# A change to a kernel

A Trainium2 kernel in Tile for eight cores. Each change is traced through the code before it is run; then its result is given, and at the end why.

## The inputs

From the reference program:

~~~python
kernel_name = 'mk_decoder_postln_d1_seqx_r8_ecb255'
~~~

The reference program's inputs, by name, type and shape, before any split over the cores:

~~~text
x: bfloat16 [8, 128, 256]
ctx_2048: bfloat16 [8, 128, 256]
L0_attn_Wq: bfloat16 [2048, 256]
L0_attn_Wk: bfloat16 [512, 256]
L0_attn_Wv: bfloat16 [512, 256]
L0_attn_Wo: bfloat16 [256, 2048]
L0_xattn_ssm_kernel: bfloat16 [16, 256]
L0_xattn_D: bfloat16 [16]
L0_ffn_W_gate: bfloat16 [16, 256]
L0_ffn_W_qkv: bfloat16 [768, 256]
~~~

## The kernel

This version passes the check below. Lines that stand in the diff are not repeated here, as marked.

~~~python
import numpy as np
# ... lines 2 to 7 stand in the diff
F32R = mybir.dt.float32r
U32 = mybir.dt.uint32
A = mybir.AluOpType
AF = mybir.ActivationFunctionType
X = mybir.AxisListType.X
ALL = [list(range(8))]
MASKED = -1e30
def input_shard_spec():
    chip = ("core_a", "core_b", "hbm")
    grp = ("core_b", "hbm")
    return {
        "x": ("core_a", None, None),
        "ctx_2048": (None, chip, None),
        "L0_attn_Wq": (grp, None),
        "L0_attn_Wk": (grp, None),
        "L0_attn_Wv": (grp, None),
        "L0_attn_Wo": (None, grp),
        "L0_xattn_ssm_kernel": (chip, None),
        "L0_xattn_D": (chip,),
    }
PERM = np.array([R * 16 + hl * 8 + i for hl in range(2) for R in range(8) for i in range(8)])
def _tables():
    inv = 1.0 / 10000.0 ** (np.arange(0, 128, 2, dtype=np.float32) / np.float32(128))
    fr = np.arange(128, dtype=np.float32)[:, None] * inv[None, :].astype(np.float32)
    C = np.repeat(np.cos(fr), 2, -1).T.astype(np.float32)
    S = np.repeat(np.sin(fr), 2, -1).T.astype(np.float32)
    sc = np.float32(128.0 ** -0.5)
    Cq = C * sc
    Sq = np.concatenate([S[64:], -S[:64]], 0) * sc
    Sk = np.concatenate([-S[:64], S[64:]], 0)
    return np.stack([Cq[:, PERM], Sq[:, PERM], C, Sk], 1).astype(np.float32)
def _consts():
    bf = ml_dtypes.bfloat16
    eye = np.eye(128, dtype=np.float32)
    ii = PERM
    mS = np.where(np.arange(128)[:, None] >= ii[None, :], 0.0, MASKED)
    em = np.zeros((128, 4, 128), np.float32)
    for r in range(4):
        for c in range(4):
# ... lines 47 to 53 stand in the diff
            sel[h * 8:(h + 1) * 8, jj, h * 8 + j] = 1.0
# ... lines 55 to 113 stand in the diff
        nc.sync.dma_start(out=wqkv[:], in_=ins["L0_ffn_W_qkv"][:, :].rearrange("(c p) e -> p c e", p=128))
        wg = sb.tile([16, 256], BF, name="wg")
# ... lines 116 to 433 stand in the diff
            inc = cc.remote_dma_broadcast_einops(every[:], fin[:], remote_sem=recv, repeat="R p f -> S p R f")
            cc.wait_inc(recv, inc, acquire=[every[:]])
        nc.sync.dma_start(out=out[:, :, :].rearrange("r p f -> p r f"), in_=every[:])
~~~

## The check

Each version is built for the chip and then run in the instruction-level simulator with its race detector on. The run must end, and the outputs must be finite and agree with the reference within bounds. A version can fail by a data race, a semaphore race, a deadlock, NaN or inf, wrong values, a read of memory that it has not written, or a refusal by the build. The simulator fills memory that was never written with NaN and refuses most reads of bytes that still belong to an earlier tile. Tile gives a tile its slot at its first write; tiles of one tag take their slots in the order in which the code first writes them, while other ready work may be reordered; a deadlock over slots is found when the kernel is built. The race detector takes semaphore waits and drains, with what follows from them, as order. Queue order serves between TensorE's matmuls and transposes, except in the row-tile case below; on another engine it does not order a compute instruction's write after an earlier compute instruction's read, whatever the distance. It also counts as data races, when nothing orders them, two engines on one PSUM bank and 32-partition quadrant, reads included; two matmuls from different row tiles of one tiling mode into one bank and quadrant; and two Pool instructions in which different Q7 cores both read or both write the same 16 partitions, the cores being counted from each operand's start partition. A wait on an engine's compute instruction covers its earlier compute instructions. Most reads of SBUF or PSUM bytes last written under another tensor's name are refused, padding included.

## Change 1, to the kernel above

~~~diff
--- before.py
+++ after.py
@@ -2,6 +2,7 @@
 import ml_dtypes
 import concourse.bass as bass
 from concourse import mybir
+from concourse.libnrt import get_dma_mask_from_physical, logical_to_physical_core_id
 BF = mybir.dt.bfloat16
 F16 = mybir.dt.float16
 F32 = mybir.dt.float32
@@ -47,7 +48,8 @@
             em[32 * r + c, c, :] = -1.0
     perm = np.zeros((128, 128), np.float32)
     perm[PERM, np.arange(128)] = 1.0
-    sel = np.zeros((128, 8, 128), np.float32)
+    sel = np.zeros((128, 9, 128), np.float32)
+    sel[:, 8] = eye
     for jj in range(8):
         j = 2 * (jj % 4) + jj // 4
         for h in range(16):
@@ -55,59 +57,81 @@
     first = np.concatenate([eye, eye, eye[::-1], perm], 1).astype(bf)
     late = np.concatenate([mS, mS.T, em.reshape(128, 512), perm.T], 1).astype(bf)
     return first, late, sel
+N_ENG = 8
+def _engines(mask, n):
+    picked = 0
+    for e in range(16):
+        if mask >> e & 1 and n:
+            picked |= 1 << e
+            n -= 1
+    assert n == 0
+    return picked
+def _route(arm, rank):
+    logical = arm.logical - arm.logical % 8 + rank
+    phys = logical_to_physical_core_id(logical, arm.node_id_4, trn_type="TRN2")
+    assert phys // 8 == int(arm) % 128 // 8
+    mask = _engines(get_dma_mask_from_physical(int(arm) % 128, phys), N_ENG)
+    return dict(pid=phys % 8, routing_id=arm.pa.rid, dma_engine_mask=mask)
 def kernel(tc, ins, outs):
     nc = tc.nc
     out = outs[0]
     xs = ins["x"]
     pid = nc.sync.partition_id()
+    V, S, G, T = nc.vector, nc.scalar, nc.gpsimd, nc.tensor
     first, late, sel = _consts()
-    t_rope = nc.inline_tensor(_tables(), name="c_rope")
-    t_first = nc.inline_tensor(np.ascontiguousarray(first), name="c_first")
+    rope_np = _tables()
+    t_ropek = nc.inline_tensor(np.ascontiguousarray(rope_np[:, 2:4]), name="c_ropek")
+    t_ropeq = nc.inline_tensor(np.ascontiguousarray(rope_np[:, 0:2]), name="c_ropeq")
+    t_first = nc.inline_tensor(np.ascontiguousarray(first[:, 0:256]), name="c_first")
+    t_second = nc.inline_tensor(np.ascontiguousarray(first[:, 256:512]), name="c_second")
     t_late = nc.inline_tensor(np.ascontiguousarray(late), name="c_late")
     t_sel = nc.inline_tensor(sel, name="c_sel")
-    par = np.zeros((8, 128, 2), np.float32)
-    for r in range(8):
-        par[r, :, r // 4] = 1.0
-    t_par = nc.inline_tensor(par, name="c_par")
     kpad = nc.dram_tensor("kpad", [2, 384], BF)
     with tc.sbuf_pool(name="sb", bufs=1) as sb, tc.sbuf_pool(name="wk", bufs=2) as wk, \
-            tc.psum_pool(name="ps", bufs=1) as pp:
+            tc.psum_pool(name="ps", bufs=1) as pp, \
+            tc.manual_schedule(engines={mybir.EngineType.PE, mybir.EngineType.DVE,
+                                        mybir.EngineType.Activation, mybir.EngineType.Pool,
+                                        mybir.EngineType.SP}):
         def ps(tag, shape, dt=F32):
-            bufs = {"q": 2, "s": 2, "t": 1, "o": 1, "y": 1, "c": 1}[tag]
+            bufs = {"q": 2, "s": 2, "t": 1, "o": 1, "y": 1, "c": 1, "d": 1}[tag]
             return pp.tile(shape, dt, name="p_" + tag, tag=tag, bufs=bufs)
         zk = sb.tile([2, 128], BF, name="zk")
-        nc.vector.memset(zk[:], 0.0)
+        V.memset(zk[:], 0.0)
         dum = sb.tile([128, 1], F32, name="dum")
-        nc.vector.memset(dum[:], 0.0)
+        V.memset(dum[:], 0.0)
+        wz = sb.tile([128, 256], BF, name="wz")
+        V.memset(wz[:], 0.0)
         dum2 = sb.tile([128, 1], F32, name="dum2")
-        nhalf = sb.tile([128, 1], F32, name="nhalf")
-        nc.gpsimd.memset(nhalf[:], -0.5)
-        iota = sb.tile([128, 16], F32, name="iota")
-        nc.gpsimd.iota(iota[:], pattern=[[1, 16]], base=0, channel_multiplier=0, allow_small_or_imprecise_dtypes=True)
-        k1st = sb.tile([128, 4, 128], BF, name="k1st")
-        nc.scalar.dma_start(out=k1st[:], in_=t_first[:].rearrange("p (a b) -> p a b", b=128))
+        pd = ps("d", [128, 256])
+        def warm(n):
+            for _ in range(n):
+                T.matmul(pd[:], lhsT=wz[:, 0:128], rhs=wz[:], start=True, stop=True)
+        warm(12)
         xt = sb.tile([128, 4, 256], BF, name="xt")
         nc.sync.dma_start(out=xt[:], in_=xs[:, :, :].rearrange("b p e -> p b e"))
-        nc.gpsimd.dma_start(out=kpad[:, 128:384], in_=ins["L0_xattn_ssm_kernel"][:, :])
-        nc.gpsimd.dma_start(out=kpad[:, 0:128], in_=zk[:])
+        k1st = sb.tile([128, 2, 128], BF, name="k1st")
+        S.dma_start(out=k1st[:], in_=t_first[:].rearrange("p (a b) -> p a b", b=128))
         wkv = sb.tile([128, 2, 256], BF, name="wkv")
-        nc.scalar.dma_start(out=wkv[:, 0], in_=ins["L0_attn_Wk"][:, :])
+        nc.sync.dma_start(out=wkv[:, 0], in_=ins["L0_attn_Wk"][:, :])
+        ropek = sb.tile([128, 2, 128], F32, name="ropek")
+        S.dma_start(out=ropek[:], in_=t_ropek[:])
         wq = sb.tile([128, 4, 256], BF, name="wq")
         nc.sync.dma_start(out=wq[:], in_=ins["L0_attn_Wq"][:, :].rearrange("(h p) e -> p h e", p=128))
-        nc.scalar.dma_start(out=wkv[:, 1], in_=ins["L0_attn_Wv"][:, :])
+        ropeq = sb.tile([128, 2, 128], F32, name="ropeq")
+        nc.sync.dma_start(out=ropeq[:], in_=t_ropeq[:])
         cx = sb.tile([128, 256], BF, name="cx")
-        nc.scalar.dma_start(out=cx[:], in_=ins["ctx_2048"][:, :, :].rearrange("b r e -> (b r) e"))
-        nc.scalar.activation(dum2[:], dum[:], AF.Exp)
-        rope = sb.tile([128, 4, 128], F32, name="rope")
-        nc.sync.dma_start(out=rope[:], in_=t_rope[:])
+        nc.sync.dma_start(out=cx[:], in_=ins["ctx_2048"][:, :, :].rearrange("b r e -> (b r) e"))
+        nc.sync.dma_start(out=wkv[:, 1], in_=ins["L0_attn_Wv"][:, :])
+        nc.sync.dma_start(out=kpad[:, 128:384], in_=ins["L0_xattn_ssm_kernel"][:, :])
+        nc.sync.dma_start(out=kpad[:, 0:128], in_=zk[:])
+        k2nd = sb.tile([128, 2, 128], BF, name="k2nd")
+        nc.sync.dma_start(out=k2nd[:], in_=t_second[:].rearrange("p (a b) -> p a b", b=128))
         wo = sb.tile([128, 2, 512], BF, name="wo")
         nc.sync.dma_start(out=wo[:], in_=ins["L0_attn_Wo"][:, :].rearrange("(c p) e -> p c e", p=128))
         tb = sb.tile([128, 2, 256], BF, name="tb")
         nc.sync.dma_start(out=tb[:], in_=bass.AP(kpad[:, :].tensor, 1, [[1, 128], [384, 2], [1, 256]]))
         dsb = sb.tile([128, 2], BF, name="dsb")
         nc.sync.dma_start(out=dsb[:], in_=ins["L0_xattn_D"][:].unsqueeze(0).broadcast_to([128, 2]))
-        parf = sb.tile([128, 2], F32, name="parf")
-        nc.sync.dma_start(out=parf[:], in_=t_par[bass.ds(pid, 1), :, :].rearrange("o p t -> (o p) t"))
         xown = sb.tile([128, 256], BF, name="xown")
         nc.sync.dma_start(out=xown[:], in_=xs[bass.ds(pid % 4, 1), :, :].rearrange("o p e -> (o p) e"))
         wqkv = sb.tile([128, 6, 256], BF, name="wqkv")
@@ -116,318 +140,426 @@
         nc.sync.dma_start(out=wg[:], in_=ins["L0_ffn_W_gate"][:, :])
         klate = sb.tile([128, 7, 128], BF, name="klate")
         nc.sync.dma_start(out=klate[:], in_=t_late[:].rearrange("p (a b) -> p a b", b=128))
-        sel_t = sb.tile([128, 8, 128], F32R, name="sel_t")
-        nc.sync.dma_start(out=sel_t[:].bitcast(F32), in_=t_sel[:])
+        sel_t = sb.tile([128, 9, 128], F32, name="sel_t")
+        nc.sync.dma_start(out=sel_t[:], in_=t_sel[:])
+        S.activation(dum2[:], dum[:], AF.Exp)
+        nhalf = sb.tile([128, 1], F32, name="nhalf")
+        G.memset(nhalf[:], -0.5)
+        iota = sb.tile([128, 16], U32, name="iota")
+        G.iota(iota[:], pattern=[[1, 16]], base=0, channel_multiplier=0)
+        wq32 = sb.tile([128, 2, 16, 32], BF, name="wq32")
+        G.memset(wq32[:], 0.0)
+        ks = sb.tile([128, 4, 32], F16, name="ks")
+        G.memset(ks[:], 0.0)
+        vs = sb.tile([128, 17], F16, name="vs")
+        G.memset(vs[:], 1.0)
+        m32 = sb.tile([128, 4, 32], F32, name="m32")
+        G.memset(m32[:], 0.0)
         idb = k1st[:, 0]
-        idsw = k1st[:, 0:2].rearrange("p a b -> p (a b)")[:, 0:192]
-        flip = k1st[:, 2]
-        permT = k1st[:, 3]
+        idsw = k1st[:].rearrange("p a b -> p (a b)")[:, 0:192]
+        flip = k2nd[:, 0]
+        permT = k2nd[:, 1]
         mask = klate[:, 0:2]
         em_t = klate[:, 2:6]
         unperm = klate[:, 6]
         idf = sb.tile([128, 128], F32, name="idf")
         idh = sb.tile([128, 128], F16, name="idh")
-        nc.vector.tensor_copy(idh[:], idb)
-        nc.gpsimd.tensor_copy(idf[:], idb)
+        V.tensor_copy(idh[:], idb)
+        G.tensor_copy(idf[:], idb)
         xT = sb.tile([128, 2, 4, 128], BF, name="xT")
-        p = ps("q", [128, 2, 4, 128], BF)
+        px = ps("q", [128, 2, 4, 128], BF)
         for c in range(2):
             for b in range(4):
-                nc.tensor.transpose(p[:, c, b], xt[:, b, c * 128:(c + 1) * 128], idb)
-        nc.vector.tensor_copy(xT[:, 0], p[:, 0])
-        nc.scalar.copy(xT[:, 1], p[:, 1])
+                T.transpose(px[:, c, b], xt[:, b, c * 128:(c + 1) * 128], idb)
+        V.tensor_copy(xT[:, 0], px[:, 0])
+        S.copy(xT[:, 1], px[:, 1])
         wkT = sb.tile([128, 2, 192], BF, name="wkT")
         p = ps("s", [128, 2, 192])
         for c in range(2):
-            nc.tensor.matmul(p[:, c], lhsT=wkv[:, 0, c * 128:(c + 1) * 128], rhs=idsw, start=True, stop=True)
-        nc.scalar.copy(wkT[:], p[:])
+            T.matmul(p[:, c], lhsT=wkv[:, 0, c * 128:(c + 1) * 128], rhs=idsw, start=True, stop=True)
+        V.tensor_copy(wkT[:, 0], p[:, 0])
+        S.copy(wkT[:, 1], p[:, 1])
+        warm(2)
         wqT = sb.tile([128, 2, 512], BF, name="wqT")
-        p = ps("q", [128, 2, 512], BF)
-        for c in range(2):
-            for h in range(4):
-                nc.tensor.transpose(p[:, c, h * 128:(h + 1) * 128], wq[:, h, c * 128:(c + 1) * 128], idb)
-        nc.vector.tensor_copy(wqT[:, 0], p[:, 0])
-        nc.scalar.copy(wqT[:, 1], p[:, 1])
+        pw = ps("q", [128, 2, 512], BF)
         kp = sb.tile([128, 4, 128], F32R, name="kp")
         kq = sb.tile([128, 4, 128], F32R, name="kq")
         pk = ps("s", [128, 4, 128])
         pks = ps("o", [128, 4, 128])
         for c in range(2):
-            nc.tensor.matmul(pk[:], lhsT=wkT[:, c, 0:128], rhs=xT[:, c], start=c == 0, stop=c == 1)
-        for c in range(2):
-            nc.tensor.matmul(pks[:], lhsT=wkT[:, c, 64:192], rhs=xT[:, c], start=c == 0, stop=c == 1)
-        def krope(hf):
+            T.matmul(pk[:], lhsT=wkT[:, c, 0:128], rhs=xT[:, c], start=c == 0, stop=c == 1)
+        for c in range(2):
+            T.matmul(pks[:], lhsT=wkT[:, c, 64:192], rhs=xT[:, c], start=c == 0, stop=c == 1)
+        for c in range(2):
+            for h in range(4):
+                T.transpose(pw[:, c, h * 128:(h + 1) * 128], wq[:, h, c * 128:(c + 1) * 128], idb)
+        S.copy(wqT[:, 0], pw[:, 0])
+        S.copy(wqT[:, 1], pw[:, 1])
+        def krope(hf, adder):
             sl = slice(2 * hf, 2 * hf + 2)
             k1 = wk.tile([128, 2, 128], F32, name="k1")
             k2 = wk.tile([128, 2, 128], F32, name="k2")
-            nc.vector.tensor_tensor(out=k1[:], in0=pk[:, sl], in1=rope[:, 2].unsqueeze(1).broadcast_to([128, 2, 128]), op=A.mult)
-            nc.vector.tensor_tensor(out=k2[:], in0=pks[:, sl], in1=rope[:, 3].unsqueeze(1).broadcast_to([128, 2, 128]), op=A.mult)
-            nc.vector.tensor_tensor(out=kp[:, sl], in0=k1[:], in1=k2[:], op=A.add)
-            nc.vector.tensor_copy(kq[0:64, sl], kp[64:128, sl].bitcast(F32))
-            nc.scalar.copy(kq[64:128, sl], kp[0:64, sl].bitcast(F32))
+            V.tensor_tensor(out=k1[:], in0=pk[:, sl], in1=ropek[:, 0].unsqueeze(1).broadcast_to([128, 2, 128]), op=A.mult)
+            V.tensor_tensor(out=k2[:], in0=pks[:, sl], in1=ropek[:, 1].unsqueeze(1).broadcast_to([128, 2, 128]), op=A.mult)
+            adder.tensor_tensor(out=kp[:, sl], in0=k1[:], in1=k2[:], op=A.add)
+            S.copy(kq[0:64, sl], kp[64:128, sl].bitcast(F32))
+            S.copy(kq[64:128, sl], kp[0:64, sl].bitcast(F32))
         def tbl(i):
-            return rope[:, i].unsqueeze(1).broadcast_to([128, 4, 128])
-        ysend = sb.tile([128, 8, 256], F16, name="ysend")
-        yrecv = sb.tile([128, 8, 256], F16, name="yrecv")
+            return ropeq[:, i].unsqueeze(1).broadcast_to([128, 4, 128])
+        ysend = sb.tile([128, 4, 256], F16, name="ysend")
+        yrecv = sb.tile([128, 4, 256], F16, name="yrecv")
         v = sb.tile([128, 4, 128], F16, name="v")
         woT = sb.tile([128, 4, 256], BF, name="woT")
-        def qstage(b):
-            pq = ps("q", [128, 4, 128])
+        pq, q1, q2, s, pn, pe, rs, rr, pt, ptT, po, oT, py = ({} for _ in range(13))
+        def Q(b):
+            pq[b] = ps("q", [128, 4, 128])
             for h in range(4):
                 for c in range(2):
-                    nc.tensor.matmul(pq[:, h], lhsT=wqT[:, c, h * 128:(h + 1) * 128],
-                                     rhs=xT[:, c, b].rearrange("p (r h i) -> p h r i", r=8, h=2),
-                                     start=c == 0, stop=c == 1)
-            q1 = wk.tile([128, 4, 128], F32R, name="q1")
-            q2 = wk.tile([128, 4, 128], F32R, name="q2")
-            nc.vector.tensor_tensor(out=q1[:], in0=pq[:], in1=tbl(0), op=A.mult)
-            nc.vector.tensor_tensor(out=q2[:], in0=pq[:], in1=tbl(1), op=A.mult)
-            return q1, q2
-        def sstage(b, q1, q2):
-            s = ps("s", [128, 4, 128])
+                    T.matmul(pq[b][:, h], lhsT=wqT[:, c, h * 128:(h + 1) * 128],
+                             rhs=xT[:, c, b].rearrange("p (r h i) -> p h r i", r=8, h=2),
+                             start=c == 0, stop=c == 1)
+        def rope1(b):
+            q1[b] = wk.tile([128, 4, 128], F32R, name="q1")
+            V.tensor_tensor(out=q1[b][:], in0=pq[b][:], in1=tbl(0), op=A.mult)
+        def rope2(b):
+            q2[b] = wk.tile([128, 4, 128], F32R, name="q2")
+            V.tensor_tensor(out=q2[b][:], in0=pq[b][:], in1=tbl(1), op=A.mult)
+        def SC(b):
+            s[b] = ps("s", [128, 4, 128])
             for h in range(4):
-                nc.tensor.matmul(s[:, h], lhsT=q1[:, h], rhs=kp[:, b], start=True, stop=False)
-                nc.tensor.matmul(s[:, h], lhsT=q2[:, h], rhs=kq[:, b], start=False, stop=True)
+                T.matmul(s[b][:, h], lhsT=q1[b][:, h], rhs=kp[:, b], start=True, stop=False)
+                T.matmul(s[b][:, h], lhsT=q2[b][:, h], rhs=kq[:, b], start=False, stop=True)
+        def MX(b):
             nm = wk.tile([128, 4], F32, name="nm")
-            nc.vector.reduce_max(nm[:], s[:], axis=X, negate=True)
-            pe = wk.tile([128, 4, 128], F32, name="pe")
-            rs = wk.tile([128, 4], F32, name="rs")
-            rr = wk.tile([128, 4], F32, name="rr")
-            pn = wk.tile([128, 4, 128], F16, name="pn")
+            V.reduce_max(nm[:], s[b][:], axis=X, negate=True)
+            pe[b] = wk.tile([128, 4, 128], F32, name="pe")
+            rs[b] = wk.tile([128, 4], F32, name="rs")
+            rr[b] = wk.tile([128, 4], F32, name="rr")
+            pn[b] = wk.tile([128, 4, 128], F16, name="pn")
             for h in range(4):
-                nc.scalar.activation(pe[:, h], s[:, h], AF.Exp, bias=nm[:, h:h + 1], accum_out=rs[:, h:h + 1])
-            for h in range(0, 4, 2):
-                nc.vector.reciprocal(rr[:, h:h + 2], rs[:, h:h + 2])
-                nc.gpsimd.tensor_tensor(out=pn[:, h:h + 2], in0=pe[:, h:h + 2],
-                                        in1=rr[:, h:h + 2].unsqueeze(2).broadcast_to([128, 2, 128]), op=A.mult)
-            return pn
-        def ostage(b, pn):
-            pt = ps("t", [128, 4, 128], F16)
+                S.activation(pe[b][:, h], s[b][:, h], AF.Exp, bias=nm[:, h:h + 1], accum_out=rs[b][:, h:h + 1])
+        def NRM(b, h, eng=None):
+            V.reciprocal(rr[b][:, h:h + 2], rs[b][:, h:h + 2])
+            if eng is None:
+                G.tensor_tensor(out=pn[b][:, h:h + 2], in0=pe[b][:, h:h + 2],
+                                in1=rr[b][:, h:h + 2].unsqueeze(2).broadcast_to([128, 2, 128]), op=A.mult)
+            else:
+                for k in (h, h + 1):
+                    V.tensor_scalar(out=pn[b][:, k], in0=pe[b][:, k], scalar1=rr[b][:, k:k + 1], scalar2=None, op0=A.mult)
+        def TR(b):
+            pt[b] = ps("t", [128, 4, 128], F16)
             for h in range(4):
-                nc.tensor.transpose(pt[:, h], pn[:, h], idh[:])
-            ptT = wk.tile([128, 4, 128], F16, name="ptT")
-            nc.vector.tensor_copy(ptT[:], pt[:])
-            po = ps("o", [128, 4, 128])
-            nc.tensor.matmul(po[:], lhsT=v[:, b], rhs=ptT[:], start=True, stop=True)
-            oT = wk.tile([128, 4, 128], F16, name="oT")
-            nc.scalar.copy(oT[:], po[:])
-            py = ps("y", [128, 256])
+                T.transpose(pt[b][:, h], pn[b][:, h], idh[:])
+        def PTT(b):
+            ptT[b] = wk.tile([128, 4, 128], F16, name="ptT")
+            V.tensor_copy(ptT[b][:], pt[b][:])
+        def PV(b):
+            po[b] = ps("o", [128, 4, 128])
+            T.matmul(po[b][:], lhsT=v[:, b], rhs=ptT[b][:], start=True, stop=True)
+        def OT(b, split=False):
+            oT[b] = wk.tile([128, 4, 128], F16, name="oT")
+            if split:
+                S.copy(oT[b][:, 0:2], po[b][:, 0:2])
+                V.tensor_copy(oT[b][:, 2:4], po[b][:, 2:4])
+            else:
+                S.copy(oT[b][:], po[b][:])
+        def Y(b):
+            py[b] = ps("y", [128, 256])
             for h in range(4):
-                nc.tensor.matmul(py[:], lhsT=oT[:, h], rhs=woT[:, h], start=h == 0, stop=h == 3)
-            for t in range(2):
-                nc.scalar.activation(ysend[:, 4 * t + b], py[:], AF.Copy, scale=parf[:, t:t + 1])
-        krope(0)
-        qq = qstage(0)
-        pn0 = sstage(0, *qq)
+                T.matmul(py[b][:], lhsT=oT[b][:, h], rhs=woT[:, h], start=h == 0, stop=h == 3)
+        def YE(b, split=False):
+            if split:
+                S.copy(ysend[:, b, 0:128], py[b][:, 0:128])
+                V.tensor_copy(ysend[:, b, 128:256], py[b][:, 128:256])
+            else:
+                V.tensor_copy(ysend[:, b], py[b][:])
+        kv = sb.tile([128, 2, 2, 8, 8, 8], F32R, name="kv")
         cT = sb.tile([128, 2, 128], BF, name="cT")
-        p = ps("c", [128, 2, 128], BF)
-        for c in range(2):
-            nc.tensor.transpose(p[:, c], cx[:, c * 128:(c + 1) * 128], idb)
-        nc.scalar.copy(cT[:], p[:])
-        kv = sb.tile([128, 2, 2, 8, 8, 8], F32R, name="kv")
         cv = cT[:].rearrange("p c (b h i) -> p c b h i", b=8, h=2)
-        for hl in range(2):
+        def KV(hl):
             for c in range(2):
                 src = cv[:, c, :, hl, :]
-                nc.gpsimd.tensor_tensor(
+                G.tensor_tensor(
                     out=kv[:, c, hl], in0=src.unsqueeze(1).broadcast_to([128, 8, 8, 8]),
                     in1=src.rearrange("p b j -> p j b").unsqueeze(3).broadcast_to([128, 8, 8, 8]), op=A.mult)
-        p = ps("y", [128, 2, 128], BF)
+        tm = sb.tile([128, 2, 256], F32R, name="tm")
+        ysrc = sb.tile([128, 2, 4, 256], F32, name="ysrc")
+        ydst = sb.tile([128, 2, 4, 256], F32, name="ydst")
+        pc = {}
+        def CONV(hl, jh):
+            pc[0] = ps("c", [128, 2, 256])
+            for jq in range(2):
+                jp = jh * 2 + jq
+                l0 = kv[:, 0, hl, 2 * jp:2 * jp + 2].rearrange("p j b i -> p (j b i)")
+                l1 = kv[:, 1, hl, 2 * jp:2 * jp + 2].rearrange("p j b i -> p (j b i)")
+                T.matmul(pc[0][:, jq], lhsT=l0, rhs=tm[:, hl, :], start=True, stop=False)
+                T.matmul(pc[0][:, jq, 128:256], lhsT=l1, rhs=tm[:, hl, 0:128], start=False, stop=True)
+        def CE(hl, jh, eng):
+            if eng is S:
+                S.copy(ysrc[:, hl, jh * 2:jh * 2 + 2], pc[0][:])
+            else:
+                V.tensor_copy(ysrc[:, hl, jh * 2:jh * 2 + 2], pc[0][:])
+        krope(0, G)
+        Q(0)
+        rope1(0)
+        rope2(0)
+        pct = ps("c", [128, 2, 128], BF)
+        for c in range(2):
+            T.transpose(pct[:, c], cx[:, c * 128:(c + 1) * 128], idb)
+        S.copy(cT[:], pct[:])
+        KV(0)
+        p = ps("t", [128, 2, 128], BF)
         wvT = sb.tile([128, 2, 128], BF, name="wvT")
         for c in range(2):
-            nc.tensor.transpose(p[:, c], wkv[:, 1, c * 128:(c + 1) * 128], idb)
-        nc.scalar.copy(wvT[:], p[:])
+            T.transpose(p[:, c], wkv[:, 1, c * 128:(c + 1) * 128], idb)
+        S.copy(wvT[:], p[:])
+        krope(1, V)
+        Q(1)
+        SC(0)
+        rope1(1)
+        MX(0)
+        rope2(1)
         pv = ps("o", [128, 4, 128])
         for b in range(4):
             for c in range(2):
-                nc.tensor.matmul(pv[:, b], lhsT=xT[:, c, b], rhs=wvT[:, c], start=c == 0, stop=c == 1)
-        nc.scalar.copy(v[:], pv[:])
-        p = ps("t", [128, 4, 256], BF)
+                T.matmul(pv[:, b], lhsT=xT[:, c, b], rhs=wvT[:, c], start=c == 0, stop=c == 1)
+        Q(2)
+        SC(1)
+        V.tensor_copy(v[:], pv[:])
+        NRM(0, 0)
+        NRM(0, 2)
+        pwo = ps("o", [128, 4, 256], BF)
         for h in range(4):
             for c in range(2):
-                nc.tensor.transpose(p[:, h, c * 128:(c + 1) * 128], wo[:, c, h * 128:(h + 1) * 128], idb)
-        nc.scalar.copy(woT[:], p[:])
-        q_1 = qstage(1)
-        krope(1)
-        pn1 = sstage(1, *q_1)
-        ostage(0, pn0)
-        q_2 = qstage(2)
-        pn2 = sstage(2, *q_2)
-        ostage(1, pn1)
-        q_3 = qstage(3)
-        pn3 = sstage(3, *q_3)
-        ostage(2, pn2)
-        ostage(3, pn3)
-        tm = sb.tile([128, 2, 256], F32R, name="tm")
+                T.transpose(pwo[:, h, c * 128:(c + 1) * 128], wo[:, c, h * 128:(h + 1) * 128], idb)
+        S.copy(woT[:], pwo[:])
+        pflip = ps("c", [128, 2, 256])
+        T.matmul(pflip[:], lhsT=flip, rhs=tb[:], start=True, stop=True)
         dsf = sb.tile([128, 2], F32, name="dsf")
-        nc.gpsimd.tensor_copy(dsf[:], dsb[:])
-        pt = ps("c", [128, 2, 256])
-        nc.tensor.matmul(pt[:], lhsT=flip, rhs=tb[:], start=True, stop=True)
+        G.tensor_copy(dsf[:], dsb[:])
+        KV(1)
+        MX(1)
+        TR(0)
+        PTT(0)
+        rope1(2)
+        NRM(1, 0)
+        rope2(2)
+        Q(3)
+        PV(0)
+        SC(2)
+        OT(0)
+        NRM(1, 2)
+        Y(0)
         for hl in range(2):
-            nc.vector.scalar_tensor_tensor(out=tm[:, hl, 0:128], in0=idf[:], scalar=dsf[:, hl:hl + 1],
-                                           in1=pt[:, hl, 0:128], op0=A.mult, op1=A.add)
-        nc.scalar.copy(tm[:, :, 128:256], pt[:, :, 128:256])
-        ysrc = sb.tile([128, 2, 4, 256], F32, name="ysrc")
-        ydst = sb.tile([128, 2, 4, 256], F32, name="ydst")
-        for hl in range(2):
-            for jh in range(2):
-                pc = ps("c", [128, 2, 256])
-                for jq in range(2):
-                    jp = jh * 2 + jq
-                    l0 = kv[:, 0, hl, 2 * jp:2 * jp + 2].rearrange("p j b i -> p (j b i)")
-                    l1 = kv[:, 1, hl, 2 * jp:2 * jp + 2].rearrange("p j b i -> p (j b i)")
-                    nc.tensor.matmul(pc[:, jq], lhsT=l0, rhs=tm[:, hl, :], start=True, stop=False)
-                    nc.tensor.matmul(pc[:, jq, 128:256], lhsT=l1, rhs=tm[:, hl, 0:128], start=False, stop=True)
-                nc.scalar.copy(ysrc[:, hl, jh * 2:jh * 2 + 2], pc[:])
+            V.scalar_tensor_tensor(out=tm[:, hl, 0:128], in0=idf[:], scalar=dsf[:, hl:hl + 1],
+                                   in1=pflip[:, hl, 0:128], op0=A.mult, op1=A.add)
+        S.copy(tm[:, :, 128:256], pflip[:, :, 128:256])
+        MX(2)
+        TR(1)
+        PTT(1)
+        rope1(3)
+        NRM(2, 0)
+        rope2(3)
+        PV(1)
+        CONV(0, 0)
+        OT(1)
+        SC(3)
+        CE(0, 0, S)
+        NRM(2, 2)
+        Y(1)
+        CONV(0, 1)
+        YE(0)
+        MX(3)
+        TR(2)
+        PTT(2)
+        CE(0, 1, V)
+        YE(1)
+        NRM(3, 0)
+        PV(2)
+        CONV(1, 0)
+        OT(2)
+        CE(1, 0, S)
+        NRM(3, 2, V)
+        Y(2)
+        CONV(1, 1)
+        TR(3)
+        PTT(3)
+        PV(3)
+        YE(2)
+        OT(3, True)
+        Y(3)
+        YE(3, True)
+        CE(1, 1, S)
         with tc.collective(replica_groups=ALL, shared_outs=[ydst[:], yrecv[:]], sems=2) as cc:
             s0, s1 = cc.sems
             inc = 0
             dv = ydst[:].rearrange("p a b c -> p a (b c)")
-            for hl in range(2):
-                inc += cc.remote_dma_broadcast_einops(
+            def conv_send(hl):
+                return cc.remote_dma_broadcast_einops(
                     dv[64 * hl:64 * hl + 64], ysrc[:, hl].rearrange("p a c -> p (a c)"), remote_sem=s0,
                     rearrange="R (a S i) f -> S (R i) a f", sizes={"a": 2})
+            inc += conv_send(0)
+            for arm in tc.SwitchCoreId([mybir.EngineType.Pool], n=128):
+                me = arm.logical % 8
+                for b in range(4):
+                    cc.remote_dma(yrecv[:, me % 4], ysend[:, b], remote_sem=s1, **_route(arm, me // 4 * 4 + b))
+            inc += conv_send(1)
+            cc.wait_inc(s1, 4 * N_ENG, acquire=[yrecv[:]])
             cc.wait_inc(s0, inc, acquire=[ydst[:]])
-            inc = cc.remote_dma_broadcast_einops(yrecv[:], ysend[:], remote_sem=s1,
-                                                 rearrange="R p S f -> S p R f")
-            cc.wait_inc(s1, inc, acquire=[yrecv[:]])
         wT = sb.tile([128, 2, 512], BF, name="wT")
-        wq32 = sb.tile([128, 2, 16, 32], BF, name="wq32")
-        nc.gpsimd.memset(wq32[:], 0.0)
         for c in range(2):
             p = ps("s", [128, 768], BF)
             for t in range(6):
-                nc.tensor.transpose(p[:, t * 128:(t + 1) * 128], wqkv[:, t, c * 128:(c + 1) * 128], idb)
-            nc.scalar.copy(wT[:, c], p[:, 256:768])
-            nc.vector.tensor_copy(wq32[:, c, :, 0:16], p[:, 0:256].rearrange("p (h d) -> p h d", d=16))
+                T.transpose(p[:, t * 128:(t + 1) * 128], wqkv[:, t, c * 128:(c + 1) * 128], idb)
+            V.tensor_copy(wT[:, c], p[:, 256:768])
+            S.copy(wq32[:, c, :, 0:16], p[:, 0:256].rearrange("p (h d) -> p h d", d=16))
         wgT = sb.tile([128, 2, 16], F32, name="wgT")
-        p = ps("c", [128, 2, 16], BF)
-        for c in range(2):
-            nc.tensor.transpose(p[:, c], wg[:, c * 128:(c + 1) * 128], idb[0:16, 0:16])
-        nc.scalar.copy(wgT[:], p[:])
-        ks = sb.tile([128, 4, 32], F16, name="ks")
-        nc.gpsimd.memset(ks[:], 0.0)
-        vs = sb.tile([128, 17], F16, name="vs")
-        nc.gpsimd.memset(vs[:], 1.0)
-        m32 = sb.tile([128, 4, 32], F32, name="m32")
-        nc.gpsimd.memset(m32[:], 0.0)
-        def layernorm(z, o):
+        p = ps("t", [128, 2, 16], BF)
+        for c in range(2):
+            T.transpose(p[:, c], wg[:, c * 128:(c + 1) * 128], idb[0:16, 0:16])
+        S.copy(wgT[:], p[:])
+        def stats(z):
             st = wk.tile([128, 6], F32, name="st")
             mv = wk.tile([128, 2], F32, name="mv")
+            ve = wk.tile([128, 1], F32, name="ve")
             rd = wk.tile([128, 1], F32, name="rd")
-            nc.vector.bn_stats(out=st[:], in_=z)
-            nc.vector.bn_aggr(out=mv[:], in_=st[:])
-            ve = wk.tile([128, 1], F32, name="ve")
-            nc.vector.tensor_scalar(out=ve[:], in0=mv[:, 1:2], scalar1=1e-5, scalar2=None, op0=A.add)
-            nc.gpsimd.tensor_tensor(out=rd[:], in0=ve[:], in1=nhalf[:], op=A.pow)
-            nc.vector.tensor_scalar(out=o, in0=z, scalar1=mv[:, 0:1], scalar2=rd[:], op0=A.subtract, op1=A.mult)
-        z1 = ps("y", [128, 256])
-        nc.tensor.matmul(z1[:], lhsT=permT, rhs=xown[:], start=True, stop=False)
-        for r in range(8):
-            nc.tensor.matmul(z1[:], lhsT=idh[:], rhs=yrecv[:, r], start=False, stop=r == 7)
-        x1 = sb.tile([128, 256], F32, name="x1")
-        layernorm(z1[:], x1[:])
-        x1b = sb.tile([128, 256], BF, name="x1b")
-        nc.scalar.copy(x1b[:], x1[:])
-        prod = sb.tile([128, 8, 256], F32R, name="prod")
-        z2 = ps("o", [128, 256])
+            V.bn_stats(out=st[:], in_=z)
+            V.bn_aggr(out=mv[:], in_=st[:])
+            V.tensor_scalar(out=ve[:], in0=mv[:, 1:2], scalar1=1e-5, scalar2=None, op0=A.add)
+            G.tensor_tensor(out=rd[:], in0=ve[:], in1=nhalf[:], op=A.pow)
+            return mv[:, 0:1], rd
+        z1 = ps("o", [128, 256])
+        T.matmul(z1[:], lhsT=permT, rhs=xown[:], start=True, stop=False)
+        warm(4)
+        for r in range(4):
+            T.matmul(z1[:], lhsT=idh[:], rhs=yrecv[:, r], start=False, stop=r == 3)
+        z1s = sb.tile([128, 256], F32, name="z1s")
+        S.copy(z1s[:], z1[:])
+        mean1, rd1 = stats(z1[:])
+        prod = sb.tile([128, 9, 256], F32R, name="prod")
+        selr = sb.tile([128, 9, 128], F32R, name="selr")
         yv = ydst[:].rearrange("p a b c -> p (a b) c")
-        nc.tensor.matmul(z2[:], lhsT=idb, rhs=x1b[:], start=True, stop=False)
-        for q, eng in enumerate((nc.vector, nc.gpsimd, nc.vector, nc.vector)):
-            eng.tensor_tensor(out=prod[:, 2 * q:2 * q + 2], in0=yv[:, 2 * q:2 * q + 2],
-                              in1=x1[:].unsqueeze(1).broadcast_to([128, 2, 256]), op=A.mult)
-        for n, jj in enumerate((0, 1, 4, 5, 2, 3, 6, 7)):
-            nc.tensor.matmul(z2[:], lhsT=sel_t[:, jj], rhs=prod[:, jj], start=False, stop=n == 7)
-        x2 = sb.tile([128, 256], F32, name="x2")
-        layernorm(z2[:], x2[:])
-        p = ps("t", [128, 2, 128])
-        for c in range(2):
-            nc.tensor.transpose(p[:, c], x2[:, c * 128:(c + 1) * 128], idf[:])
-        x2T = sb.tile([128, 2, 128], F32, name="x2T")
+        z1b = z1s[:].unsqueeze(1).broadcast_to([128, 2, 256])
+        for q in (0, 1):
+            V.scalar_tensor_tensor(out=prod[:, 2 * q:2 * q + 2], in0=z1b, scalar=mean1,
+                                   in1=yv[:, 2 * q:2 * q + 2], op0=A.subtract, op1=A.mult)
+        V.tensor_scalar(out=prod[:, 8], in0=z1s[:], scalar1=mean1, scalar2=None, op0=A.subtract)
+        for lo, hi in ((0, 5), (5, 9)):
+            S.activation(selr[:, lo:hi], sel_t[:, lo:hi], AF.Copy, scale=rd1[:])
+        for q in (2, 3):
+            V.scalar_tensor_tensor(out=prod[:, 2 * q:2 * q + 2], in0=z1b, scalar=mean1,
+                                   in1=yv[:, 2 * q:2 * q + 2], op0=A.subtract, op1=A.mult)
+        z2 = ps("y", [128, 256])
+        warm(8)
+        for n, jj in enumerate((0, 1, 2, 3, 8, 4, 5, 6, 7)):
+            T.matmul(z2[:], lhsT=selr[:, jj], rhs=prod[:, jj], start=n == 0, stop=n == 8)
+        z2s = sb.tile([128, 256], F32, name="z2s")
+        S.copy(z2s[:], z2[:])
+        mean2, rd2 = stats(z2[:])
+        zc = sb.tile([128, 256], F32, name="zc")
+        V.tensor_scalar(out=zc[:], in0=z2s[:], scalar1=mean2, scalar2=None, op0=A.subtract)
+        warm(6)
+        p = ps("o", [128, 2, 128])
+        for c in range(2):
+            T.transpose(p[:, c], zc[:, c * 128:(c + 1) * 128], idf[:])
+        zcT = sb.tile([128, 2, 128], F32, name="zcT")
+        zch = sb.tile([128, 2, 128], F16, name="zch")
+        V.tensor_copy(zcT[:], p[:])
+        S.copy(zch[:], p[:])
+        x2f = sb.tile([128, 256], F16, name="x2f")
+        G.tensor_scalar(out=x2f[:], in0=zc[:], scalar1=rd2[:], scalar2=None, op0=A.mult)
+        pg = ps("c", [128, 16])
+        for c in range(2):
+            T.matmul(pg[:], lhsT=zcT[:, c], rhs=wgT[:, c], start=c == 0, stop=c == 1)
+        pkv = ps("q", [128, 2, 16, 16])
+        for c in range(2):
+            T.matmul(pkv[:], lhsT=zch[:, c], rhs=wT[:, c], start=c == 0, stop=c == 1)
+        px2 = ps("t", [128, 2, 128], F16)
+        for c in range(2):
+            T.transpose(px2[:, c], x2f[:, c * 128:(c + 1) * 128], idh[:])
         x2h = sb.tile([128, 2, 128], F16, name="x2h")
-        nc.vector.tensor_copy(x2T[:], p[:])
-        nc.scalar.copy(x2h[:], p[:])
-        x2f = sb.tile([128, 256], F16, name="x2f")
-        nc.scalar.copy(x2f[:], x2[:])
-        pg = ps("c", [128, 16])
-        for c in range(2):
-            nc.tensor.matmul(pg[:], lhsT=x2T[:, c], rhs=wgT[:, c], start=c == 0, stop=c == 1)
-        pkv = ps("q", [128, 2, 16, 16])
-        for c in range(2):
-            nc.tensor.matmul(pkv[:], lhsT=x2h[:, c], rhs=wT[:, c], start=c == 0, stop=c == 1)
+        S.copy(x2h[:], px2[:])
+        lg = sb.tile([128, 16], F32, name="lg")
+        mx = sb.tile([128, 8], F32, name="mx")
+        ix = sb.tile([128, 8], U32, name="ix")
+        oh = sb.tile([128, 16], F32, name="oh")
+        V.tensor_copy(lg[:], pg[:])
+        V.max(out=mx[:], in_=lg[:])
+        V.max_index(out=ix[:], in_max=mx[:], in_values=lg[:])
+        V.tensor_tensor(out=oh[:], in0=iota[:], in1=ix[:, 0:1].broadcast_to([128, 16]), op=A.is_equal)
+        kvm = sb.tile([128, 2, 16, 16], F32, name="kvm")
+        kvs = sb.tile([128, 2, 16], F32, name="kvs")
+        ohb = oh[:].unsqueeze(2).broadcast_to([128, 16, 16])
+        V.tensor_tensor(out=kvm[:, 0], in0=pkv[:, 0], in1=ohb, op=A.mult)
+        V.reduce_sum(kvs[:, 0], kvm[:, 0].rearrange("p h d -> p d h"), axis=X)
+        V.tensor_scalar(out=ks[:, :, 0:16], in0=kvs[:, 0].unsqueeze(1).broadcast_to([128, 4, 16]),
+                        scalar1=rd2[:], scalar2=None, op0=A.mult)
         pqT = ps("q", [128, 4, 128])
         for q in range(4):
             for c in range(2):
-                nc.tensor.matmul(pqT[:, q], lhsT=wq32[:, c, 4 * q:4 * q + 4].rearrange("p h d -> p (h d)"),
-                                 rhs=x2h[:, c].rearrange("p (h r i) -> p r h i", h=2, r=8), start=c == 0, stop=c == 1)
+                T.matmul(pqT[:, q], lhsT=wq32[:, c, 4 * q:4 * q + 4].rearrange("p h d -> p (h d)"),
+                         rhs=x2h[:, c].rearrange("p (h r i) -> p r h i", h=2, r=8), start=c == 0, stop=c == 1)
         qT = sb.tile([128, 4, 128], F16, name="qT")
-        nc.scalar.activation(qT[:], pqT[:], AF.Copy, scale=0.25)
-        pz = ps("y", [128, 256])
-        nc.tensor.matmul(pz[:], lhsT=unperm, rhs=x2f[:], start=True, stop=True)
-        mx = sb.tile([128, 8], F32, name="mx")
-        ix = sb.tile([128, 8], U32, name="ix")
-        lg = sb.tile([128, 16], F32, name="lg")
-        nc.vector.tensor_copy(lg[:], pg[:])
-        nc.vector.max(out=mx[:], in_=lg[:])
-        nc.vector.max_index(out=ix[:], in_max=mx[:], in_values=lg[:])
-        ixf = sb.tile([128, 1], F32, name="ixf")
-        nc.vector.tensor_copy(ixf[:], ix[:, 0:1])
-        oh = sb.tile([128, 16], F32, name="oh")
-        nc.vector.tensor_scalar(out=oh[:], in0=iota[:], scalar1=ixf[:], scalar2=None, op0=A.is_equal)
-        kvm = sb.tile([128, 2, 16, 16], F32, name="kvm")
-        kvs = sb.tile([128, 2, 16], F32, name="kvs")
-        ohb = oh[:].unsqueeze(2).broadcast_to([128, 16, 16])
-        nc.vector.tensor_tensor(out=kvm[:, 0], in0=pkv[:, 0], in1=ohb, op=A.mult)
-        nc.vector.reduce_sum(kvs[:, 0], kvm[:, 0].rearrange("p h d -> p d h"), axis=X)
-        nc.vector.tensor_copy(ks[:, :, 0:16], kvs[:, 0].unsqueeze(1).broadcast_to([128, 4, 16]))
-        pkT = ps("t", [128, 128], F16)
-        nc.tensor.transpose(pkT[:], ks[:].rearrange("p a b -> p (a b)"), idh[:])
-        ksT = sb.tile([128, 128], F16, name="ksT")
-        nc.vector.tensor_copy(ksT[:], pkT[:])
-        for r in range(4):
-            s = ps(("s", "s", "o", "c")[r], [128, 4, 128])
-            nc.tensor.matmul(s[:], lhsT=idb, rhs=mask[:, 0].unsqueeze(1).broadcast_to([128, 4, 128]),
-                             start=True, stop=False)
-            for c in range(4):
-                nc.tensor.matmul(s[:, c], lhsT=qT[32 * r:32 * r + 16, c], rhs=ksT[32 * r:32 * r + 16, :],
-                                 start=False, stop=c == 3)
-            nc.vector.reduce_max(m32[:, r, 0:4], s[:], axis=X)
+        S.activation(qT[:], pqT[:], AF.Copy, scale=0.25)
         nmx = sb.tile([128, 1], F32, name="nmx")
-        nc.gpsimd.tensor_scalar(out=nmx[:], in0=mx[:, 0:1], scalar1=-1.0, scalar2=None, op0=A.mult)
+        G.tensor_scalar(out=nmx[:], in0=mx[:, 0:1], scalar1=rd2[:], scalar2=-1.0, op0=A.mult, op1=A.mult)
         ge = sb.tile([128, 16], F32, name="ge")
         gs = sb.tile([128, 1], F32, name="gs")
-        nc.scalar.activation(ge[:], lg[:], AF.Exp, bias=nmx[:], accum_out=gs[:])
+        S.activation(ge[:], lg[:], AF.Exp, bias=nmx[:], scale=rd2[:], accum_out=gs[:])
         vsb = sb.tile([128, 16, 16], F32, name="vsb")
-        nc.scalar.copy(vsb[:], pkv[:, 1])
-        nc.gpsimd.tensor_tensor(out=kvm[:, 1], in0=vsb[:], in1=ohb, op=A.mult)
+        S.copy(vsb[:], pkv[:, 1])
+        sS = []
+        for r in range(4):
+            sS.append(ps(("s", "s", "o", "c")[r], [128, 4, 128]))
+            T.matmul(sS[r][:], lhsT=idb, rhs=mask[:, 0].unsqueeze(1).broadcast_to([128, 4, 128]),
+                     start=True, stop=False)
+        pkT = ps("t", [128, 128], F16)
+        T.transpose(pkT[:], ks[:].rearrange("p a b -> p (a b)"), idh[:])
+        ksT = sb.tile([128, 128], F16, name="ksT")
+        V.tensor_copy(ksT[:], pkT[:])
+        for r in range(4):
+            for c in range(4):
+                T.matmul(sS[r][:, c], lhsT=qT[32 * r:32 * r + 16, c], rhs=ksT[32 * r:32 * r + 16, :],
+                         start=False, stop=c == 3)
+        for r in range(4):
+            V.reduce_max(m32[:, r, 0:4], sS[r][:], axis=X)
+        G.tensor_tensor(out=kvm[:, 1], in0=vsb[:], in1=ohb, op=A.mult)
+        pm = ps("t", [128, 128])
+        warm(5)
+        T.transpose(pm[:], m32[:].rearrange("p r c -> p (r c)"), idf[:])
+        mT = sb.tile([128, 128], BF, name="mT")
+        V.tensor_copy(mT[:], pm[:])
         top = sb.tile([128, 1], F32, name="top")
-        nc.vector.reciprocal(top[:], gs[:])
-        nc.vector.reduce_sum(kvs[:, 1], kvm[:, 1].rearrange("p h d -> p d h"), axis=X)
-        nc.vector.tensor_scalar(out=vs[:, 0:16], in0=kvs[:, 1], scalar1=top[:], scalar2=None, op0=A.mult)
-        pm = ps("t", [128, 128])
-        nc.tensor.transpose(pm[:], m32[:].rearrange("p r c -> p (r c)"), idf[:])
-        mT = sb.tile([128, 128], BF, name="mT")
-        nc.vector.tensor_copy(mT[:], pm[:])
+        V.reciprocal(top[:], gs[:])
+        V.reduce_sum(kvs[:, 1], kvm[:, 1].rearrange("p h d -> p d h"), axis=X)
+        V.tensor_scalar(out=vs[:, 0:16], in0=kvs[:, 1], scalar1=top[:], scalar2=rd2[:], op0=A.mult, op1=A.mult)
         pT = sb.tile([128, 4, 4, 128], F16, name="pT")
-        py2 = ps("t", [128, 16, 17])
-        for r in range(4):
-            s = ps(("s", "s", "o", "c")[r], [128, 4, 128])
-            nc.tensor.matmul(s[:], lhsT=idb, rhs=mask[:, 1].unsqueeze(1).broadcast_to([128, 4, 128]),
-                             start=True, stop=False)
-            nc.tensor.matmul(s[:], lhsT=ksT[32 * r:32 * r + 16, :], rhs=qT[32 * r:32 * r + 16], start=False, stop=False)
+        sT = []
+        for r in range(4):
+            sT.append(ps(("s", "s", "o", "c")[r], [128, 4, 128]))
+            T.matmul(sT[r][:], lhsT=idb, rhs=mask[:, 1].unsqueeze(1).broadcast_to([128, 4, 128]),
+                     start=True, stop=False)
+        for r in range(4):
+            T.matmul(sT[r][:], lhsT=ksT[32 * r:32 * r + 16, :], rhs=qT[32 * r:32 * r + 16], start=False, stop=False)
+        for r in range(4):
             for c in range(4):
-                nc.tensor.matmul(s[:, c], lhsT=em_t[32 * r:32 * r + 16, c], rhs=mT[32 * r:32 * r + 16], start=False, stop=c == 3)
-            nc.scalar.activation(pT[:, r], s[:], AF.Exp)
+                T.matmul(sT[r][:, c], lhsT=em_t[32 * r:32 * r + 16, c], rhs=mT[32 * r:32 * r + 16], start=False, stop=c == 3)
+        pz = ps("y", [128, 256])
+        T.matmul(pz[:], lhsT=unperm, rhs=x2f[:], start=True, stop=True)
+        py2 = ps("q", [128, 16, 17])
+        for r in range(4):
+            S.activation(pT[:, r], sT[r][:], AF.Exp)
             for c in range(4):
-                nc.tensor.matmul(py2[:, 4 * c + r], lhsT=pT[:, r, c], rhs=vs[:], start=True, stop=True)
+                T.matmul(py2[:, 4 * c + r], lhsT=pT[:, r, c], rhs=vs[:], start=True, stop=True)
         r16 = sb.tile([128, 16], F32, name="r16")
-        nc.vector.reciprocal(r16[:], py2[:, :, 16])
+        V.reciprocal(r16[:], py2[:, :, 16])
         yn = sb.tile([128, 16, 16], F32, name="yn")
-        nc.vector.tensor_tensor(out=yn[:], in0=py2[:, :, 0:16], in1=r16[:].unsqueeze(2).broadcast_to([128, 16, 16]), op=A.mult)
+        V.tensor_tensor(out=yn[:], in0=py2[:, :, 0:16], in1=r16[:].unsqueeze(2).broadcast_to([128, 16, 16]), op=A.mult)
         z3 = sb.tile([128, 256], F32, name="z3")
-        nc.vector.tensor_tensor(out=z3[:], in0=yn[:].rearrange("p a b -> p (a b)"), in1=pz[:], op=A.add)
+        V.tensor_tensor(out=z3[:], in0=yn[:].rearrange("p a b -> p (a b)"), in1=pz[:], op=A.add)
         fin = sb.tile([128, 256], BF, name="fin")
-        layernorm(z3[:], fin[:])
+        mean3, rd3 = stats(z3[:])
+        V.tensor_scalar(out=fin[:], in0=z3[:], scalar1=mean3, scalar2=rd3[:], op0=A.subtract, op1=A.mult)
         every = sb.tile([128, 8, 256], BF, name="every")
         with tc.collective(replica_groups=ALL, shared_outs=[every[:]], sems=1) as cc:
             (recv,) = cc.sems
~~~

### Trace

1. Hunks in order.
- Imports of two routing helpers.
- `sel` grows to 9 planes, plane 8 = `eye`. `_engines` and `_route` are new.
- Constants are split into `c_ropek`, `c_ropeq`, `c_first` and `c_second`; `par` is gone.
- `tc.manual_schedule` covers all five engines. PSUM tag `d` and `warm` are added.
- DMAs move to `nc.sync`. `wq32`, `ks`, `vs`, `m32` memsets move to the front.
- Attention is split into Q, SC, MX, NRM, TR, PTT, PV, OT, Y and YE, interleaved by hand with CONV and CE.
- `ysend` and `yrecv` shrink to 4 planes.
- In the one collective with `s0`, `s1`, `remote_dma` inside `SwitchCoreId` replaces the broadcast of `ysend`, and both waits now follow the sends.
- The first and second layernorms defer `rd1` and `rd2`. The score loops are split.

2. Constants. `rope_np[:, 2:4]` is C and Sk, read as `ropek[:, 0]` and `ropek[:, 1]`. `rope_np[:, 0:2]` is Cq and Sq, read through `tbl(0)` and `tbl(1)`. `first[:, 0:256]` is eye, eye, so `idsw` (192 columns) fits. `first[:, 256:512]` is flipped eye and perm, read as `flip = k2nd[:, 0]` and `permT = k2nd[:, 1]`. All indices agree.

3. PSUM space: does the ninth slot fit? The dictionary gives q 2, s 2, t, o, y, c, d = 9 slots where it gave 8.
- Largest tiles: q 2048 B, s 2048, o 2048 (`pwo` and `po`), c 2048, y 1024, d 1024.
- For t: `pt` 4x128 F16 = 1024, `p` for `wvT` 512, `p` for `wgT` 64, `px2` 512, `pkT` 256, `pm` 512, so 1024. The old 2048 B `woT` tile is now in o, and the 1088 B `py2` is now in q.
- In bytes: 4096+4096+2048+2048+1024+1024+1024 = 15360, under the 16384 of the eight banks.
- With every slot rounded up to a whole bank, nine banks exceed eight and the build would refuse. The byte total fits only if 1 KiB tiles may pair in a bank. This stays open as the main risk.

4. If d shares a bank with y or t, do accumulations survive? The Trainium skill's PSUM page says a `first_mm` matmul clears bits over the whole bank and quadrants. `warm` uses `start=True`.
- `warm(4)` lies between the start of `z1` and its additions, but `z1` is now in o, a full bank.
- `z2` in y has `warm(8)` before its first matmul and `warm(6)` after its last.
- The `py` groups have no `warm` inside, and `sS` and `sT` use full banks.
No group is cut. `warm(6)` beside the reads of `z2` would need an order if d and y share a bank.

5. Slot order, tag q: px, pw, pq0..pq3, pkv, pqT, py2 in two slots. Q(0) needs px copied out, done above it. Q(1) needs `pw`, copied by two `S.copy`. Q(2) needs rope1(0) and rope2(0). Q(3) needs rope1(1) and rope2(1). `py2` needs `pqT` read into `qT`, which is earlier. No wait points backwards.

6. Tag s: SC(1) needs `pk`, read by krope(0) and krope(1), both before it. SC(2) needs MX(0), and SC(3) needs MX(1). The two `wqkv` tiles need MX(2) and MX(3). Tag o: pv after krope(1), pwo after the `v` copy, PV(0) after `woT`, PV(1) after OT(0), PV(3) after OT(2). Tag c: each CONV follows the CE of the previous one, so reusing `pc[0]` reads the right tile.

7. Tag y with one slot: Y(0), then Y(1), CONV(0,1), and only then YE(0). Can this lock? TensorE at Y(1) waits for YE(0) on VectorE. VectorE before YE(0) has the reciprocal of NRM(2,2), which needs MX(2), which needs SC(2), issued before Y(1). YE(0) itself needs Y(0) only. ScalarE's CE(0,0) needs CONV(0,0), also before Y(1). TensorE stalls but no cycle forms. Y(2) follows YE(1), and Y(3) follows YE(2).

8. `wk` tiles, two buffers: q1 for b=2 needs SC(0), for b=3 SC(1). `pe` at MX(2) needs NRM(0,0) and NRM(0,2); at MX(3) it needs NRM(1,2), which stands before Y(0). `pn` for b=2 needs TR(0), for b=3 TR(1). `ptT` for b=2 needs PV(0). `oT` for b=2 needs Y(0), for b=3 Y(1). Closed by program order on each engine.

9. Engine legality. GpSimd's compute instructions read `idb`, `k1`, `k2`, `pe`, `rr`, `cT`, `dsb`, `ve`, `nhalf`, `zc`, `rd2`, `mx`, `vsb`, `oh`: all SBUF, all starting at partition 0, so no PSUM operand and no crossing of cores. F32R operands `kp`, `kq`, `q1`, `q2`, `tm`, `kv`, `prod`, `selr` are each written by an instruction whose output is F32R.

10. First reads. `vs[:, 16]` comes from the memset to 1.0. The `ks` and `wq32` gaps come from zero memsets, and `m32` too. `kpad` is written by two DMAs before `tb`, whose highest index in a row is 1+127+255 = 383. `wz` precedes `warm(12)`. `pd` is never read.

11. Exchange. For me=5, b=2 the peer is 4+2 = 6 and the slot is 1. The old parity mask zeroed the other group of four, so four sources suffice. Each receiver gets four sends of 8 engines: 4 * 8 = 32 = `4 * N_ENG`. 128 partitions divide over 8 engines. `s0` sums both `conv_send` values. Each semaphore has one wait on its full total, so no partial count meets it. The collective's own handshake covers `yrecv` and `ydst`, which have no earlier writer.

12. Numerics. `prod[:, 8]` is z1 minus the mean, against eye times `rd1`; the other planes carry (z1-mean)*y with `sel*rd1`. The sum is x1 plus the convolution term. K comes from unscaled `zch` times `rd2`, V takes `rd2` in the `vs` scale, and Q from scaled `x2h`. Gate: exp(rd2*lg - rd2*max), and argmax is unchanged because `rd2` is positive. `iota` and `ix` are both U32 for `is_equal`. Values agree.

13. Row tiles: `sS[r]` and `sT[r]` for r=0..3 lie in four different slots s, s, o, c, so different row tiles of one tiling mode never write one bank. `py2` uses full rows.

14. Weighing. Slots, exchange and values close. The riskiest item is tag `d`: whole-bank rounding would give a build refusal, the only strong alternative. The tile sizes, with t, y and d each at most 1024 B and `z1` kept out of y while `warm` runs, sum to 15360 B and keep every accumulation whole. The forecast is a pass, with notable doubt left on that space line.

Verdict before the run: it passes the check (chance of passing: 60 in 100).

### Result

The version was refused by the build.

~~~text
ValueError: Not enough space for pool "ps" with 18 kb per partition, max_allocated=0 in MemoryType.PSUM. There was 8 banks left
Pool allocated at kernel.py:113
~~~

## Trying a fix

Step 3 found this: tag `d` adds a ninth slot. Each slot takes a whole 2 KiB bank, so pool "ps" needs the message's 18 kb against 8 banks. One slot must go. Every `warm` call stands where the earlier `y` tile's readers are already issued, so `warm` can borrow `y`.

~~~diff
--- before.py
+++ after.py
@@ -94,5 +94,5 @@
                                         mybir.EngineType.SP}):
         def ps(tag, shape, dt=F32):
-            bufs = {"q": 2, "s": 2, "t": 1, "o": 1, "y": 1, "c": 1, "d": 1}[tag]
+            bufs = {"q": 2, "s": 2, "t": 1, "o": 1, "y": 1, "c": 1}[tag]
             return pp.tile(shape, dt, name="p_" + tag, tag=tag, bufs=bufs)
         zk = sb.tile([2, 128], BF, name="zk")
@@ -103,6 +103,6 @@
         V.memset(wz[:], 0.0)
         dum2 = sb.tile([128, 1], F32, name="dum2")
-        pd = ps("d", [128, 256])
         def warm(n):
+            pd = ps("y", [128, 256])
             for _ in range(n):
                 T.matmul(pd[:], lhsT=wz[:, 0:128], rhs=wz[:], start=True, stop=True)
~~~

Eight slots make 16 KiB, exactly the eight banks. `warm(4)` runs inside `z1`, but that is in `o`. `z2` is first written after `warm(8)`, and `warm(6)` waits only for the already issued copy and `bn_stats` of `z2`; `pz` follows `warm(5)`. No cycle or cut accumulation is expected. The main doubt is a second fault that the refusal hid, most likely in the routed sends of the exchange. Chance of passing: 77 in 100.

The patched version passed the check.

The pass confirms that eight slots fit and that borrowing `y` locks nothing; the version was not run on a chip. The patch cures the fault for the check and keeps `warm`. It adds two waits for other engines' reads: `warm(4)` waits for the reads of `py[3]`, and `warm(6)` for those of `z2`, where `pd` in a slot of its own would have waited for neither. Tag `t`, whose earlier tiles are also read before each `warm` call, is another place, untested. The feared second fault did not show.

## Why change 1 failed

The deciding rule is the builder's padding of every PSUM slot to at least one whole bank, which the refusal and the pass bear out. The Trainium skill's PSUM page gives eight banks of 2 KiB per partition. Before the change, the `bufs` counts summed to eight and no tile was larger than a bank, so the pool filled PSUM exactly.

On a chip. The build refuses this version, so no program exists and nothing reaches a chip.

The trace in hindsight. Step 3 reached the deciding place and left it undecided. Its sum of 15360 bytes is right, but it wrote that "The byte total fits only if 1 KiB tiles may pair in a bank. This stays open as the main risk", and step 14 forecast a pass on that total. Pairing was never checked. The old dictionary already filled the banks, so one more tag of any size could not fit.

Step 4 reasoned about `d` sharing a bank with `y` or `t`, which separate slots do not do. Its list of where the `warm` calls stand is still useful for the patched version, where `warm` and the `y` tiles take turns in one slot: `z1` is in `o`, and no `warm` call stands inside an accumulation group of tag `y`. The order that it asks for beside the reads of `z2` then comes from the slot: the tile of `warm(6)` waits for the last use of `z2`.

To carry over. When a change adds a tag to a PSUM pool and no tile is placed with `offset=`, count slots in whole 2 KiB banks rather than bytes: a pool whose `bufs` already sum to eight then has no room for even a 1 KiB tile under a new tag.
